# A change to a kernel

A Trainium2 kernel in raw Bass for eight cores. Each change is traced through the code before it is run; then its result is given, and at the end why.

## The inputs

From the reference program:

~~~python
kernel_name = 'mk_macaron_d1_jaxref_1024_ed7284'
def setup_inputs(seed: int = 0):
    np.random.seed(seed)
    _w = jnp.asarray
    def _L0_attn_setup():
        import jax, jax.numpy as jnp
        import numpy as np
        import math
        N, T, D_MODEL = (4, 2048, 1024)
        NHEAD = 16
        HEAD_DIM = D_MODEL // NHEAD
        ROTARY_DIM = 64
        WINDOW = (128, 128)
        ROPE_BASE = 10000.0
        def _rope_cos_sin(seq_len, rotary_dim, dtype):
            inv_freq = 1.0 / ROPE_BASE ** (jnp.arange(0, rotary_dim, 2, dtype=jnp.float32) / rotary_dim)
            t = jnp.arange(seq_len, dtype=jnp.float32)
            freqs = jnp.outer(t, inv_freq)
            return (jnp.cos(freqs).astype(dtype), jnp.sin(freqs).astype(dtype))
        def _apply_rope(x, cos, sin):
            r = ROTARY_DIM
            x_rot, x_pass = (x[..., :r], x[..., r:])
            x1, x2 = (x_rot[..., :r // 2], x_rot[..., r // 2:])
            c = cos[None, :, None, :]
            s = sin[None, :, None, :]
            out = jnp.concatenate([x1 * c - x2 * s, x1 * s + x2 * c], axis=-1)
            return jnp.concatenate([out, x_pass], axis=-1)
        def _sliding_window_bias(seq_len, window, dtype):
            i = jnp.arange(seq_len)[:, None]
            j = jnp.arange(seq_len)[None, :]
            keep = (j - i >= -window[0]) & (j - i <= window[1])
            return jnp.where(keep, jnp.zeros((), dtype), jnp.full((), -jnp.inf, dtype))
        key = jax.random.key(seed)
        k1, k2, k3 = jax.random.split(key, 3)
        x = jax.random.normal(k1, (N, T, D_MODEL), dtype=jnp.float32)
        Wqkv = jax.random.normal(k2, (D_MODEL, 3 * D_MODEL), dtype=jnp.float32) * (1.0 / math.sqrt(D_MODEL))
        Wout = jax.random.normal(k3, (D_MODEL, D_MODEL), dtype=jnp.float32) * (1.0 / math.sqrt(D_MODEL))
        bout = jnp.zeros((D_MODEL,), dtype=jnp.float32)
        return {'x': x, 'Wqkv': Wqkv, 'Wout': Wout, 'bout': bout}
    _L0_attn_in = _L0_attn_setup()
    def _L0_ffn_setup():
        import jax, jax.numpy as jnp
        import numpy as np
        B, S, H, E = (2, 8192, 1024, 8)
        SCALE = 0.5
        key = jax.random.key(seed)
        k1, k2 = jax.random.split(key)
        x = jax.random.normal(k1, (B, S, H), dtype=jnp.float32)
        gate_w = jax.random.normal(k2, (E, H), dtype=jnp.float32) * 0.02
        coeff = SCALE * (1.0 + 0.05 * jnp.arange(E, dtype=jnp.float32))
        expert_w = coeff[:, None, None] * jnp.eye(H, dtype=jnp.float32)
        return {'x': x, 'gate_w': gate_w, 'expert_w': expert_w}
    _L0_ffn_in = _L0_ffn_setup()
    _d = {
        "L0_attn_x": _L0_attn_in["x"],
        "L0_attn_Wqkv": _L0_attn_in["Wqkv"],
        "L0_attn_Wout": _L0_attn_in["Wout"],
        "L0_attn_bout": _L0_attn_in["bout"],
        "L0_ffn_gate_w": _L0_ffn_in["gate_w"],
        "L0_ffn_expert_w": _L0_ffn_in["expert_w"],
    }
    _x0 = _d["L0_attn_x"]
    _d["L0_attn_x"] = jax.random.normal(jax.random.fold_in(jax.random.key(seed), 1), (2, 8192, 1024), dtype=_x0.dtype)
    del _x0
    return _d
~~~

## The kernel

This version passes the check below. Parts that the changes do not touch are left out, as marked.

~~~python
from contextlib import ExitStack
import numpy as np
import concourse.bass as bass
import concourse.mybir as mybir
from concourse.bass_utils import run_bass_kernel_spmd
F32 = mybir.dt.float32
BF16 = mybir.dt.bfloat16
I32 = mybir.dt.int32
U32 = mybir.dt.uint32
AF = mybir.ActivationFunctionType
ALU = mybir.AluOpType
AX = mybir.AxisListType
NEG = -1.0e30
D = 1024
KC = 8
NE = 8
ROT = 32
EPS = 1e-5
OWN = 2048
HALO = 128
T = OWN + 2 * HALO
NT = [T // 128, OWN // 128]
NSL = [NT[0] + 7, NT[1] + 7]
SKIP = 8192
C_ID, C_SWAP, C_TRI, C_IOTA = 0, 128, 256, 384
C_THR = 512
C_E8 = C_THR + 27
C_TT = C_E8 + 8
C_SIDX = C_TT + 18
C_P = C_SIDX + 25
C_N = C_P + 1
HEAD = 12
XR, XTR = 12, 13
SEQ = [[(s, 0) for s in range(HEAD)] + [(s, 1) for s in range(HEAD)]
       + [(s, p) for s in range(HEAD, NSL[0]) for p in range(2)],
       [(s, p) for s in range(NSL[1]) for p in range(2)]]
AT = [{x: i for i, x in enumerate(q)} for q in SEQ]
TURN = [{s: AT[f][(s - 1, 0)] for s in range(1, NSL[f])} for f in range(2)]
STAT = [{s: AT[f][(s - 4, 0)] for s in range(4, NSL[f])} for f in range(2)]
SHIFT = [{s: AT[f][(s - 3, 0)] for s in range(3, NSL[f])} for f in range(2)]
for _s in range(HEAD, NSL[0]):
    TURN[0][_s] = AT[0][(_s - 1, 1)]
    STAT[0][_s] = AT[0][(_s - 3, 0)] if _s >= HEAD + 3 else AT[0][(6 + _s - HEAD + _s - HEAD, 1)]
    SHIFT[0][_s] = STAT[0][_s] + 1
LATE = 5
def turned_at(f, s):
    return XTR - LATE + (s - HEAD) % LATE if f == 0 and s >= HEAD else s % XTR
def turned_user(f, s):
    if f == 0 and s >= HEAD:
        return s - LATE if s >= HEAD + LATE else (XTR - LATE + s - HEAD if s < HEAD + LATE - 1 else None)
    return s - XTR if s >= XTR else None
BATCHES = [[(0, HEAD), (HEAD, NSL[0])], [(0, NSL[1])]]
W1_EARLY = [(0, 0), (0, 1), (0, 2), (0, 3), (0, 6), (0, 7), (1, 0), (1, 1), (1, 2)]
W1_LATE = [(h, k) for h in range(2) for k in range(KC) if (h, k) not in W1_EARLY]
GROUPS = [(0, 4), (4, 4), (8, 4), (12, 4), (16, 2)]
CHUNKS = [(0, 4), (4, 4), (8, 4), (12, 4), (16, 2)]
QRANGE = [(1, 3), (4, 4), (8, 4), (12, 4), (16, 1)]
CHUNK_OF = [c for c, (t0, n) in enumerate(CHUNKS) for _ in range(n)]
MAIN0 = 12
NP = 128
END = MAIN0 + NP + 10
def wout_slot(n):
    return MAIN0 + 8 * (n + 1) + 2
DENSE = {}
for _i in range(8):
    DENSE[_i] = [("v", _i // 2, _i % 2)]
    DENSE[8 + _i] = [("k", 0, _i), ("q", 0, _i)]
for _n in range(16):
    for _h in range(2):
        DENSE[wout_slot(_n) + _h] = [("wo", _n, _h)]
def due(key):
    kind, a, b = key
    if kind == "v":
        return 8 * (a - 2) - 1
    t0 = (CHUNKS if kind == "k" else QRANGE)[a][0]
    return 8 * (t0 - (2 if kind == "k" else 1)) + b - 4
_u = MAIN0 + 4
for _x in sorted([("k", c, d) for c in range(1, 5) for d in range(8)]
                 + [("q", c, d) for c in range(1, 5) for d in range(8)]
                 + [("v", t, h) for t in range(4, 18) for h in range(2)],
                 key=lambda x: (due(x), x)):
    while any(y[0] == "wo" for y in DENSE.get(_u, [])) or len(DENSE.get(_u, [])) >= (
            2 if _u < MAIN0 + 10 or _u >= MAIN0 + 100 else 1):
        _u += 1
    assert _u <= MAIN0 + due(_x), (_u - MAIN0, _x, due(_x))
    DENSE.setdefault(_u, []).append(_x)
D_ORD = {}
for _u in sorted(DENSE):
    for _x in DENSE[_u]:
        D_ORD[_x] = len(D_ORD)
ROPE = {}
for _u in sorted(DENSE):
    for _x in DENSE[_u]:
        if _x[0] in "kq":
            ROPE.setdefault(_u + 1, []).append(_x)
R_ORD = {}
for _u in sorted(ROPE):
    for _x in ROPE[_u]:
        R_ORD[_x] = len(R_ORD)
def span_of(key):
    return (CHUNKS if key[0] == "k" else QRANGE)[key[1]]
LN_AT = [-4, -3, -2, -1, 2, 4, 6, 8] + [MAIN0 + s for s in (8, 13, 18, 23, 30, 37, 45, 53, 66, 76)]
LN_SLOT = {u: t for t, u in enumerate(LN_AT)}
OT_SLOT = {wout_slot(n) - 1: n for n in range(16)}
TB_ORD = {}
for _u in range(-4, END):
    if _u in LN_SLOT:
        TB_ORD[("ln", LN_SLOT[_u])] = len(TB_ORD)
    if _u in OT_SLOT:
        TB_ORD[("ot", OT_SLOT[_u])] = len(TB_ORD)
GT_SLOT = {}
for _n in range(16):
    GT_SLOT[wout_slot(_n) + 3] = ("gt", _n, 0)
    GT_SLOT[wout_slot(_n) + 4] = ("gt", _n, 1)
    GT_SLOT[wout_slot(_n) + 5] = ("gs", _n, 0)
AX_ORD = {}
for _u in range(0, END):
    if _u in GT_SLOT:
        AX_ORD[GT_SLOT[_u]] = len(AX_ORD)
    for _x in ROPE.get(_u, []):
        AX_ORD[_x] = len(AX_ORD)
def chunk_of(key):
    return {"k": key[1], "q": key[1], "v": CHUNK_OF[key[1]], "wo": -1}[key[0]]
def ring_parts(t0, n, ring):
    a = t0 % ring
    m = min(n, ring - a)
    return [(a, m)] + ([(0, n - m)] if n > m else [])
def build_program():
    nc = bass.Bass("TRN2", target_bir_lowering=False)
    x_d = nc.dram_tensor("x", [T, D], F32, kind="ExternalInput").ap()
    xt_d = nc.dram_tensor("xt", [len(GROUPS), 128, KC * 512], F32, kind="ExternalInput").ap()
    wqkv_d = nc.dram_tensor("wqkv", [D, 3 * D], F32, kind="ExternalInput").ap()
    wout_d = nc.dram_tensor("wout", [D, D], F32, kind="ExternalInput").ap()
    bout_d = nc.dram_tensor("bout", [1, D], F32, kind="ExternalInput").ap()
    gw_d = nc.dram_tensor("gw", [128, KC * NE], F32, kind="ExternalInput").ap()
    wexp_d = nc.dram_tensor("wexp", [2, KC, 128, NE * 512], F32, kind="ExternalInput").ap()
    cst_d = nc.dram_tensor("cst", [128, C_N], F32, kind="ExternalInput").ap()
    crep_d = nc.dram_tensor("crep", [128, T], F32, kind="ExternalInput").ap()
    srep_d = nc.dram_tensor("srep", [128, T], F32, kind="ExternalInput").ap()
    biasq_d = nc.dram_tensor("biasq", [128, 3 * 384], F32, kind="ExternalInput").ap()
    out_d = nc.dram_tensor("out", [OWN, D], F32, kind="ExternalOutput").ap()
    x1_d = nc.dram_tensor("x1", [T, D], F32, kind="Internal").ap()
    x2_d = nc.dram_tensor("x2d", [OWN, D], F32, kind="Internal").ap()
    wbf_d = nc.dram_tensor("wexp_bf", [2, KC, 128, NE * 512], BF16, kind="Internal").ap()
    stack = ExitStack()
    def sem(name):
        return stack.enter_context(nc.semaphore(name))
    def ring(name, n):
        return [sem(f"{name}{i}") for i in range(n)]
# ... lines 150 to 153 left out
    s_w0 = ring("ld_w0_", 2)
    s_wk, s_wq, s_wv, s_wo = ring("ld_wk", 2), ring("ld_wq", 2), sem("ld_wv"), sem("ld_wo")
    s_rp = ring("ld_rope", 2)
    s_lx = ring("ld_x1n", 4)
    s_x1b = ring("ld_x1", 2)
    s_x2st = ring("st_x2_", 2)
# ... lines 160 to 180 left out
    s_xta = sem("slot_evicted")
    s_mm = sem("slot_matmul")
    s_ep = sem("half_added")
    s_bar = sem("phase_end")
# ... lines 185 to 194 left out
    s_ax = sem("aux_matmul")
    s_axev = sem("aux_evicted")
    s_ro = sem("rope_done")
    s_sc = sem("scores")
    s_mx = sem("masked_max")
    s_ex = sem("exps")
# ... lines 201 to 205 left out
    s_act = sem("act_self")
    A0 = 16512
    def at(name, off, shape, dt):
        return nc.alloc_sbuf_tensor_at(name, shape, dt, offset=A0 + off)
    w_k = [[at(f"w_{p}_{k}", p * 65536 + k * 8192, [128, NE * 512], BF16)
            for k in range(KC)] for p in range(2)]
    w_at = [[A0 + p * 65536 + k * 8192 for k in range(KC)] for p in range(2)]
    xs = [at(f"xs{i}", 131072 + i * 4096, [128, D], F32) for i in range(XR)]
    xTs = [at(f"xTs{i}", 180224 + i * 2048, [128, D], BF16) for i in range(XTR)]
    def xt_of(f, s):
        return xTs[turned_at(f, s)]
    def xn_of(f, s):
        return xTs[XTR - LATE + (s + 1 - HEAD) % LATE if f == 0 and s >= HEAD else (s + 1) % XTR]
    xtg = [at(f"xtg{i}", 131072 + i * 16384, [128, KC * 512], F32) for i in range(3)]
    scg = [at(f"scg{i}", 192512 + i * 2048, [128, 512], F32) for i in range(2)]
    ones_f = at("ones_f", 196608, [128, 128], F32)
    stage_c = at("stage_c", 197120, [128, 256], F32)
    so = 180224
    oh = at("oh", so, [128, 144], BF16)
    eq = at("eq", so + 288, [128, 144], F32)
    cum = at("cum", so + 864, [128, 144], F32)
    exc = at("exc", so + 1440, [128, 144], F32)
    pr_ = at("pr_", so + 2016, [128, 144], F32)
    ge = at("ge", so + 2592, [128, 18 * 26], F32)
    sel = at("sel", so + 4480, [128, 18 * 128], BF16)
# ... lines 231 to 247 left out
    qq = at("qq", 138560, [128, KC * 1024], BF16)
    wo = at("wo", 154944, [128, KC * D], BF16)
    lb = [at(f"lb{i}", 171328 + i * 2048, [128, D], BF16) for i in range(2)]
    pp = [at(f"pp{i}", 175424 + i * 1536, [128, 768], BF16) for i in range(2)]
# ... lines 252 to 259 left out
    def keep(name, n, dt, size):
        off = top[0]
        top[0] += (n * size + 31) // 32 * 32
        return at(name, off, [128, n], dt)
    cst = keep("cst_sb", C_N - 256, F32, 4)
    idb = keep("idb", 128, BF16, 2)
    swp = keep("swp", 128, BF16, 2)
    tri = keep("tri", 128, BF16, 2)
# ... lines 268 to 288 left out
    def cs(col, n):
        o = col if col < 128 else col - 256
        return cst[:, o:o + n]
    ident = cs(C_ID, 128)
    with ExitStack() as ps:
        big = ps.enter_context(nc.psum_tensor("big", [128, 2048], F32))
        pg = ps.enter_context(nc.psum_tensor("pg", [128, 512], F32))
        srt = ps.enter_context(nc.psum_tensor("srt", [128, 512], F32))
        ptx = [ps.enter_context(nc.psum_tensor(f"ptx{i}", [128, 1024], BF16)) for i in range(2)]
    with ExitStack() as ps:
        p_s = ps.enter_context(nc.psum_tensor("p_s", [128, 1024], F32))
        p_t = ps.enter_context(nc.psum_tensor("p_t", [128, 1024], BF16))
        p_o = ps.enter_context(nc.psum_tensor("p_o", [128, 512], F32))
        p_d = ps.enter_context(nc.psum_tensor("p_d", [128, 1024], F32))
        p_a = ps.enter_context(nc.psum_tensor("p_a", [128, 512], F32))
        p_b = ps.enter_context(nc.psum_tensor("p_b", [128, 1024], BF16))
# ... lines 305 to 308 left out
    def dense_ready(key):
        n = D_ORD[key]
        return s_df[n % 2], n // 2 + 1
    def stores_of(total, n, i):
        return (total - i + n - 1) // n
    def rows_moved(f, s):
        return (f * stores_of(NSL[0], XR, s % XR) + s // XR + 1) * 16
    SL = [0, NSL[0]]
    HS = [0, 2 * NSL[0]]
    def tensor_program(t):
        def sort(f):
            n = NT[f] * NE
            t.wait_ge(s_oh, f + 1)
            t.matmul(srt[:, 0:n], tri[:], oh[:, 0:n], start=True, stop=True)
            t.matmul(srt[:, 144:144 + n], onb[:], oh[:, 0:n],
                     start=True, stop=True).then_inc(s_rk, 1)
            t.wait_ge(s_sel, f + 1)
            m = 2 * NSL[f]
            for tt in range(NT[f]):
                mm = t.matmul(pg[:, 0:m], sel[:, tt * 128:(tt + 1) * 128],
# ... lines 329 to 331 left out
        def expert(reg):
            v = t.snap(reg, donate=True, min_val=0, max_val=7 * 512)
            twice = t.compute_val(v * 2)
            t.free_register(reg)
            return v, twice
        def expert_matmul(v, p, k, dst, lhsT):
            adr = t.compute_val(v * 2 + w_at[p][k])
            mm = t.matmul(dst, lhsT, w_k[p][k][:, bass.ds(v, 512)],
                          start=k == 0, stop=k == KC - 1)
            t.free_register(adr.val)
            return mm
        def slots(f):
# ... lines 344 to 347 left out
            def turn(s):
                t.wait_ge(s_xn, SL[f] + s + 1)
                if s >= 2:
                    t.wait_ge(s_xta, SL[f] + s - 1)
                for k in range(KC):
                    mm = t.transpose(ptx[s % 2][:, k * 128:(k + 1) * 128],
                                     xn_of(f, s)[:, k * 128:(k + 1) * 128], idb[:])
                mm.then_inc(s_xt, 1)
# ... lines 356 to 358 left out
            for n, (s, p) in enumerate(SEQ[f]):
# ... lines 360 to 369 left out
                if n >= 4:
                    t.wait_ge(s_ep, HS[f] + n - 3)
                for k in range(KC):
                    mm = expert_matmul(vals[s][0], p, k, big[:, (n % 4) * 512:(n % 4 + 1) * 512],
                                       xt_of(f, s)[:, k * 128:(k + 1) * 128])
                mm.then_inc(s_mm, 1)
            for v, twice in vals:
                t.free_register(twice.val)
# ... lines 378 to 383 left out
        def token_scores(g):
            t.wait_ge(s_gev, g + 1)
            t0, m = GROUPS[g]
            for i in range(m):
                mm = t.transpose(pg[:, (t0 + i) * NE:(t0 + i + 1) * NE],
                                 scg[g % 2][0:NE, i * 128:(i + 1) * 128], ident[0:NE, 0:NE])
            mm.then_inc(s_pg, 1)
# ... lines 391 to 405 left out
        slots(0)
        t.wait_ge(s_ep, HS[1])
        t.drain().then_inc(s_bar, 1)
        t.wait_ge(s_bar, nb_all)
        def scores(j):
            n, hp = j // 8, j % 8
            qt = n + 1
            need = [R_ORD[("q", CHUNK_OF[qt], hp)]] + [
                R_ORD[("k", CHUNK_OF[x], hp)] for x in (qt - 1, qt, qt + 1)]
            t.wait_ge(s_ro, max(need) + 1)
            if j:
                t.wait_ge(s_ex, 2 * j)
            qp = qt % 8
            for h in range(2):
                done = 0
                for (a, m) in ring_parts(qt - 1, 3, 12):
                    mm = t.matmul(p_s[:, h * 512 + done * 128: h * 512 + (done + m) * 128],
                                  qq3[64 * h:64 * h + 64, hp, qp * 128:(qp + 1) * 128],
                                  kk3[64 * h:64 * h + 64, hp, a * 128:(a + m) * 128],
                                  start=True, stop=True)
                    done += m
            mm.then_inc(s_sc, 1)
        def turn_p(j):
            t.wait_ge(s_ex, 2 * j + 2)
            if j:
                t.wait_ge(s_ptev, j)
            for i in range(6):
                mm = t.transpose(p_t[:, i * 128:(i + 1) * 128],
                                 pp[j % 2][:, i * 128:(i + 1) * 128], idb[:])
            mm.then_inc(s_tr, 1)
        def weigh(j):
# ... lines 437 to 439 left out
            og = 3 * n + hp // 3
            if hp % 3 == 0 and og:
                t.wait_ge(s_on, og)
            if hp == 0:
# ... lines 444 to 453 left out
        def dense(key):
# ... lines 455 to 457 left out
            if n >= 2:
                t.wait_ge(s_df[r], n // 2)
            if kind == "wo":
                t.wait_ge(s_tbev, TB_ORD[("ot", a)] + 1)
                if a == 0:
                    t.wait_ge(s_wo, 16)
                for k in range(KC):
                    mm = t.matmul(p_d[:, r * 512:(r + 1) * 512], oT[:, k * 128:(k + 1) * 128],
                                  wo[:, k * D + b * 512: k * D + (b + 1) * 512],
                                  start=k == 0, stop=k == KC - 1)
            elif kind == "v":
# ... lines 469 to 472 left out
                for k in range(KC):
                    mm = t.matmul(p_d[:, r * 512:(r + 1) * 512],
                                  xnT[c % 2][:, k * 512 + p0: k * 512 + p0 + 128],
                                  wv[:, k * D + b * 512: k * D + (b + 1) * 512],
                                  start=k == 0, stop=k == KC - 1)
            else:
                t0, m = span_of(key)
                f0 = (t0 - CHUNKS[a][0]) * 128
                t.wait_ge(s_tbev, TB_ORD[("ln", t0 + m - 1)] + 1)
                if kind == "k":
                    t.wait_ge(s_wk[b // 4], 16)
                    wt = wk
                else:
                    t.wait_ge(s_wq[b // 4], 16)
                    wt = wq
                for k in range(KC):
# ... lines 489 to 493 left out
        def swap(key):
            m = span_of(key)[1]
            t.wait_ge(*dense_ready(key))
            if AX_ORD[key]:
                t.wait_ge(s_axev, AX_ORD[key])
            t.matmul(p_a[:, 0:m * 128], swp[:], raw[R_ORD[key] % 4][:, 0:m * 128],
                     start=True, stop=True).then_inc(s_ax, 1)
        def turn_ln(x):
            t.wait_ge(s_nm, x + 1)
            if TB_ORD[("ln", x)]:
                t.wait_ge(s_tbev, TB_ORD[("ln", x)])
            for k in range(KC):
                mm = t.transpose(p_b[:, k * 128:(k + 1) * 128],
                                 lb[x % 2][:, k * 128:(k + 1) * 128], idb[:])
            mm.then_inc(s_tb, 1)
        def turn_o(n):
            t.wait_ge(s_on, 3 * (n + 1))
            t.wait_ge(s_tbev, TB_ORD[("ot", n)])
            for k in range(KC):
                mm = t.transpose(p_b[:, k * 128:(k + 1) * 128], oo[:, k * 128:(k + 1) * 128], idb[:])
            mm.then_inc(s_tb, 1)
        def gate2(key):
            kind, n, h = key
            t.wait_ge(s_axev, AX_ORD[key])
            if kind == "gt":
                t.wait_ge(*dense_ready(("wo", n, h)))
                for k in range(4):
                    mm = t.transpose(p_a[:, k * 128:(k + 1) * 128],
                                     x2[n % 2][:, (4 * h + k) * 128:(4 * h + k + 1) * 128], ident)
            else:
                for k in range(KC):
                    mm = t.matmul(p_a[:, 0:NE], x2T[k // 4][:, (k % 4) * 128:(k % 4 + 1) * 128],
                                  gwc[:, k * NE:(k + 1) * NE], start=k == 0, stop=k == KC - 1)
            mm.then_inc(s_ax, 1)
        for u in range(-4, END):
            j = u - MAIN0
            if 0 <= j + 1 < NP:
                scores(j + 1)
            if u in LN_SLOT:
                turn_ln(LN_SLOT[u])
            if u in OT_SLOT:
                turn_o(OT_SLOT[u])
            if u in GT_SLOT:
                gate2(GT_SLOT[u])
            for key in DENSE.get(u, []):
                dense(key)
            for key in ROPE.get(u, []):
                swap(key)
            if 0 <= j < NP:
                turn_p(j)
            if 0 <= j - 1 < NP:
                weigh(j - 1)
        t.wait_ge(s_axev, len(AX_ORD))
        t.drain().then_inc(s_bar, 1)
        t.wait_ge(s_bar, 2 * nb_all)
        sort(1)
        slots(1)
    def vector_program(v):
        made = [0]
        def mine(ins):
            ins.then_inc(s_dve, 1)
            made[0] += 1
        def settled():
            v.wait_ge(s_dve, made[0])
        def sort(f):
            n, sl = NT[f], NSL[f]
            sc = sc_all[:, 0:n * NE].rearrange("p (t e) -> p t e", e=NE)
            e3 = eq[:, 0:n * NE].rearrange("p (t e) -> p t e", e=NE)
# ... lines 562 to 570 left out
            settled()
            mine(v.tensor_reduce(n18[:, 0:n], e3, AX.X, ALU.min))
            settled()
            v.tensor_tensor(oh3, e8, n18[:, 0:n][:, :, None].broadcast_to((128, n, NE)),
# ... lines 575 to 606 left out
            mine(v.tensor_scalar(eof[:, 0:sl], sm8[:, 32:32 + sl], 7.0, 512.0,
                                 ALU.min, ALU.mult))
            mine(v.tensor_tensor(exc3, exc3, sm8[:, 0:8][:, :, None].broadcast_to((128, NE, n)),
                                 ALU.add))
# ... lines 611 to 644 left out
        def stats(src, dst):
            mine(v.bn_stats(bst[:, 0:6], src[:, 0:512]))
            mine(v.bn_stats(bst[:, 6:12], src[:, 512:1024]))
            settled()
            return v.bn_aggr(dst, bst[:, 0:12])
        def slots(f):
            def row_stats(s):
                v.wait_ge(s_g[s % XR], rows_moved(f, s))
                settled()
                if SL[f] + s:
                    v.wait_ge(s_st, SL[f] + s)
                stats(xs[s % XR], smv[:, 2 * s:2 * s + 2]).then_inc(s_st, 1)
            def row_shifts(s):
                v.wait_ge(s_rs, SL[f] + s + 1)
                mine(v.scalar_tensor_tensor(snb[:, s:s + 1], smv[:, 2 * s:2 * s + 1], -1.0,
                                            srs[:, s:s + 1], ALU.mult, ALU.mult))
                mine(v.tensor_scalar(sat[:, s:s + 1], srs[:, s:s + 1], 0.5, 1.0,
                                     ALU.mult, ALU.add))
                settled()
                v.tensor_scalar(sbt[:, s:s + 1], snb[:, s:s + 1], 0.5, None,
                                ALU.mult).then_inc(s_ab, 1)
# ... lines 666 to 671 left out
            for n, (s, p) in enumerate(SEQ[f]):
                if n in stat_at and stat_at[n] < HEAD:
                    row_stats(stat_at[n])
                if n in shift_at:
                    row_shifts(shift_at[n])
                if n in stat_at and stat_at[n] >= HEAD:
                    row_stats(stat_at[n])
                if p == 0:
                    v.wait_ge(s_t, SL[f] + s + 1)
                v.wait_ge(s_mm, HS[f] + n + 1)
                half = xs[s % XR][:, p * 512:(p + 1) * 512]
                v.scalar_tensor_tensor(half, big[:, (n % 4) * 512:(n % 4 + 1) * 512], 0.5, half,
# ... lines 684 to 688 left out
        v.wait_ge(s_cst, 64)
        mine(v.tensor_copy(idb[:], ident))
        mine(v.tensor_copy(swp[:], stage_c[:, 0:128]))
        mine(v.tensor_copy(tri[:], stage_c[:, 128:256]))
# ... lines 693 to 695 left out
        v.tensor_tensor(gwc[:].rearrange("p (k e) -> p k e", e=NE),
                        gw_raw[:].rearrange("p (k e) -> p k e", e=NE),
                        gsum[:][:, None, :].broadcast_to((128, KC, NE)),
                        ALU.subtract).then_inc(s_con, 1)
        v.wait_ge(s_pg, len(GROUPS))
        mine(v.tensor_copy(sc_all[:, 0:NT[0] * NE], pg[:, 0:NT[0] * NE]))
        sort(0)
# ... lines 703 to 706 left out
        def masked_max(j):
            qt = j // 8 + 1
            var = 1 if qt == 1 else (2 if qt == 16 else 0)
            edge = msk[:, var * 384:(var + 1) * 384]
            v.wait_ge(s_sc, j + 1)
            if j == 0:
                v.wait_ge(s_msk, 16)
            for h in range(2):
                i = 2 * (j % 2) + h
                sc = p_s[:, h * 512:h * 512 + 384]
                v.tensor_tensor_reduce(sc, sc, edge, 1.0, -NEG, ALU.add, ALU.min,
                                       mxn[:, i:i + 1]).then_inc(s_mx, 1)
        def norm_o(j):
            n, hp = j // 8, j % 8
            if hp not in (2, 5, 7):
                return
            h0 = hp // 3 * 6
            m = 2 * (hp + 1) - h0
            v.wait_ge(s_pv, j + 1)
            if hp == 2 and n:
                v.wait_ge(s_tb, TB_ORD[("ot", n - 1)] + 1)
            o3 = p_o[:, 0:m * 65].rearrange("p (h c) -> p h c", c=65)
# ... lines 729 to 735 left out
        def lift(key):
# ... lines 737 to 739 left out
            if kind == "v":
# ... lines 741 to 744 left out
                v.tensor_copy(vv4[:, a % 10, 8 * b:8 * b + 8, 0:64],
                              p_d[:, r * 512:(r + 1) * 512].rearrange("p (h c) -> p h c", c=64)
                              ).then_inc(s_df[r], 1)
            if kind == "wo":
                v.wait_ge(s_dn, n + 1)
                v.wait_ge(s_xb, a + 1)
# ... lines 751 to 753 left out
        def rotate(key):
# ... lines 755 to 762 left out
            v.wait_ge(s_t1, i + 1)
            v.tensor_tensor(rr, p_a[:, 0:w_], rsn[c % 2][:, f0:f0 + w_], ALU.mult
                            ).then_inc(s_axev, 1)
            if kind == "k":
                dst = kk3[:, d, t0 % 12 * 128:t0 % 12 * 128 + w_]
                if last >= 12:
                    v.wait_ge(s_sc, 8 * (last - 11))
            else:
                dst = qq3[:, d, t0 % 8 * 128:t0 % 8 * 128 + w_]
                if last >= 8:
                    v.wait_ge(s_sc, 8 * (last - 8))
            v.wait_ge(s_axev, AX_ORD[key] + 1)
            v.tensor_tensor(dst, t1[i % 3][:, 0:w_], rr, ALU.add).then_inc(s_ro, 1)
        def shift1(x):
            v.wait_ge(s_r1, x + 1)
            v.scalar_tensor_tensor(nbt[:, x:x + 1], mv[:, 2 * x:2 * x + 1], -1.0,
                                   rst[:, x:x + 1], ALU.mult, ALU.mult).then_inc(s_nb, 1)
        stat1_at = {LN_AT[x] - 4: x for x in range(18)}
        shift1_at = {LN_AT[x] - 3: x for x in range(18)}
        for u in range(-14, END):
            j = u - MAIN0
            if 0 <= j + 1 < NP:
                masked_max(j + 1)
            if u in GT_SLOT and GT_SLOT[u][0] == "gs":
                n = GT_SLOT[u][1]
                v.wait_ge(s_ax, AX_ORD[GT_SLOT[u]] + 1)
                v.tensor_copy(sc_all[:, n * NE:(n + 1) * NE], p_a[:, 0:NE]).then_inc(s_axev, 1)
            if u in stat1_at:
                x = stat1_at[u]
                v.wait_ge(s_lx[x % 4], 16 * (x // 4 + 1))
                settled()
                if x:
                    v.wait_ge(s_mv, x)
                stats(lx[x % 4], mv[:, 2 * x:2 * x + 2]).then_inc(s_mv, 1)
            if u in shift1_at:
                shift1(shift1_at[u])
            for key in DENSE.get(u, []):
                lift(key)
            for key in ROPE.get(u, []):
                rotate(key)
            if 0 <= j - 1 < NP:
                norm_o(j - 1)
        v.wait_ge(s_axev, len(AX_ORD))
        settled()
        v.drain().then_inc(s_bar, 1)
# ... lines 808 to 810 left out
    def scalar_program(s):
        made = [0]
        def rstd(var, dst, sm_in, cnt, sm_out):
            s.wait_ge(sm_in, cnt)
            i = made[0] % 2
            if made[0] >= 1:
                s.wait_ge(s_act, made[0])
            s.activation(lnv[:, i:i + 1], var, AF.Ln, bias=epsc[:, 0:1]).then_inc(s_act, 1)
            made[0] += 1
            s.wait_ge(s_act, made[0])
            s.activation(dst, lnv[:, i:i + 1], AF.Exp, scale=-0.5).then_inc(sm_out, 1)
        def slots(f):
            def row_rstd(i):
                if lo <= i < hi:
                    rstd(smv[:, 2 * i + 1:2 * i + 2], srs[:, i:i + 1], s_st, SL[f] + i + 1, s_rs)
            def row_norm(i):
                if not lo <= i < hi:
                    return
                s.wait_ge(s_ab, SL[f] + i + 1)
                if turned_user(f, i + 1) is not None and (f or i + 1 != HEAD):
                    s.wait_ge(s_mm, HS[f] + AT[f][(turned_user(f, i + 1), 1)] + 1)
                s.activation(xn_of(f, i)[:], xs[i % XR][:], AF.Identity, bias=snb[:, i:i + 1],
                             scale=srs[:, i:i + 1]).then_inc(s_xn, 1)
            def lift_slot(i):
                if not lo <= i < hi:
                    return
                s.wait_ge(s_xt, SL[f] + i + 1)
                if f == 0 and i == HEAD:
                    s.wait_ge(s_mm, HS[f] + AT[f][(turned_user(f, i), 1)] + 1)
                s.copy(xt_of(f, i)[:], ptx[i % 2][:]).then_inc(s_xta, 1)
            for lo, hi in BATCHES[f]:
                if lo:
                    row_rstd(lo)
                    row_norm(lo)
                    for i in range(lo, hi):
                        row_rstd(i + 1)
                        lift_slot(i)
                        row_norm(i + 1)
                    continue
                for i in range(lo - 3, hi):
                    row_rstd(i + 3)
# ... lines 852 to 862 left out
        def exps(j):
            if j >= 2:
                s.wait_ge(s_tr, j - 1)
            for h in range(2):
                i = 2 * (j % 2) + h
                s.wait_ge(s_mx, 2 * j + h + 1)
                s.activation(pp[j % 2][:, h * 384:(h + 1) * 384],
                             p_s[:, h * 512: h * 512 + 384], AF.Exp,
                             bias=mxn[:, i:i + 1], scale=-1.0).then_inc(s_ex, 1)
        def lift_p(j):
            s.wait_ge(s_tr, j + 1)
            if j >= 2:
                s.wait_ge(s_pv, j - 1)
            s.copy(pT[j % 2][:], p_t[:, 0:768]).then_inc(s_ptev, 1)
        def lift_raw(key):
            kind, a, b = key
            if kind not in "kq":
                return
            n, i, m = D_ORD[key], R_ORD[key], span_of(key)[1]
            r = n % 2
            s.wait_ge(s_dn, n + 1)
            if i >= 4:
                s.wait_ge(s_ro, i - 3)
            s.activation(raw[i % 4][:, 0:m * 128], p_d[:, r * 512: r * 512 + m * 128], AF.Copy,
                         scale=-0.125 if kind == "q" else 1.0).then_inc(s_df[r], 1)
        def lift_ln(x):
            c = CHUNK_OF[x]
            p0 = (x - CHUNKS[c][0]) * 128
            s.wait_ge(s_tb, TB_ORD[("ln", x)] + 1)
            if c >= 2:
                s.wait_ge(s_dn, max(D_ORD[y] for y in D_ORD if chunk_of(y) == c - 2) + 1)
            s.copy(xnT[c % 2][:].rearrange("p (k t) -> p k t", t=512)[:, :, p0:p0 + 128],
                   p_b[:].rearrange("p (k t) -> p k t", t=128)).then_inc(s_tbev, 1)
        def lift_o(n):
            s.wait_ge(s_tb, TB_ORD[("ot", n)] + 1)
            if n:
                s.wait_ge(s_dn, D_ORD[("wo", n - 1, 1)] + 1)
            s.copy(oT[:], p_b[:]).then_inc(s_tbev, 1)
        def lift_gt(key):
            kind, n, h = key
            if kind != "gt":
                return
            s.wait_ge(s_ax, AX_ORD[key] + 1)
            s.copy(x2T[h][:], p_a[:]).then_inc(s_axev, 1)
        def norm1(x):
            s.wait_ge(s_nb, x + 1)
            if x >= 2:
                s.wait_ge(s_tb, TB_ORD[("ln", x - 2)] + 1)
            s.activation(lb[x % 2][:], lx[x % 4][:], AF.Identity, bias=nbt[:, x:x + 1],
                         scale=rst[:, x:x + 1]).then_inc(s_nm, 1)
        rstd1_at = {LN_AT[x] - 4: x for x in range(18)}
        norm1_at = {LN_AT[x] - 2: x for x in range(18)}
        for u in range(-14, END):
            j = u - MAIN0
            if u in GT_SLOT:
                lift_gt(GT_SLOT[u])
            if 0 <= j + 1 < NP:
                exps(j + 1)
            if u in LN_SLOT:
                lift_ln(LN_SLOT[u])
            if u in OT_SLOT:
                lift_o(OT_SLOT[u])
            for key in DENSE.get(u, []):
                lift_raw(key)
            if u in rstd1_at:
                x = rstd1_at[u]
                rstd(mv[:, 2 * x + 1:2 * x + 2], rst[:, x:x + 1], s_mv, x + 1, s_r1)
            if u in norm1_at:
                norm1(norm1_at[u])
            if 0 <= j < NP:
                lift_p(j)
        s.drain().then_inc(s_bar, 1)
        s.wait_ge(s_bar, 2 * nb_all)
        slots(1)
    def pool_program(g):
        bound = [g.to_reg(NT[f] * 128 - 1) for f in range(2)]
        src_d, dst_d = [x_d, x2_d], [x1_d, out_d]
        def load_w0(p, k):
            g.dma_start(w_k[p][k][:], wexp_d[p, k]).then_inc(s_w0[p], 16)
        def clear(f):
            for i in range(XR):
                g.memset(xs[i][:], 0.0).then_inc(s_mem, 1)
            g.wait_ge(s_mem, (f + 1) * XR)
        def gather(f, s):
            if s >= XR:
                g.wait_ge(s_sct[s % XR], rows_moved(f, s - XR))
            g.indirect_dma_start(xs[s % XR][:], None, src_d[f][:, :],
                                 bass.IndirectOffsetOnAxis(ap=idx[:, s:s + 1], axis=0),
                                 bounds_check=bound[f], oob_is_err=False
                                 ).then_inc(s_g[s % XR], 16)
        def scale_rows(f, s):
            g.wait_ge(s_ab, SL[f] + s + 1)
            g.wait_ge(s_xn, SL[f] + s + 1)
            g.tensor_scalar(xs[s % XR][:], xs[s % XR][:], sat[:, s:s + 1], sbt[:, s:s + 1],
                            ALU.mult, ALU.add).then_inc(s_t, 1)
        def scatter(f, s):
            g.wait_ge(s_ep, HS[f] + AT[f][(s, 1)] + 1)
            g.indirect_dma_start(dst_d[f][:, :],
                                 bass.IndirectOffsetOnAxis(ap=idx[:, s:s + 1], axis=0),
                                 xs[s % XR][:], None,
                                 bounds_check=bound[f], oob_is_err=False
                                 ).then_inc(s_sct[s % XR], 16)
        def load_wv(q):
            g.dma_start(wv[:, 2 * q * D:2 * (q + 1) * D].rearrange("p (k f) -> p k f", f=D),
                        wqkv_d[2 * q * 128:2 * (q + 1) * 128, 2 * D:3 * D].rearrange(
                            "(k p) f -> p k f", p=128)).then_inc(s_wv, 16)
        def load_qk(wt, c0, h, sm_):
            g.dma_start(wt[:].rearrange("p (k f) -> p k f", f=D)[:, :, h * 512:(h + 1) * 512],
                        wqkv_d[:, c0 + h * 512:c0 + (h + 1) * 512].rearrange(
                            "(k p) f -> p k f", p=128)).then_inc(sm_, 16)
        g.wait_ge(s_xg[1], 16)
        for k in range(KC):
            load_w0(0, k)
        g.wait_ge(s_gm, len(GROUPS))
        clear(0)
        g.wait_ge(s_idx, 1)
        for s in range(HEAD):
            gather(0, s)
        for k in range(KC):
            load_w0(1, k)
        for s in range(HEAD):
            scale_rows(0, s)
        lead = 2
        for s in range(lead):
            scatter(0, s)
        for i in range(NSL[0] - HEAD):
            if lead + i < HEAD + 1:
                scatter(0, lead + i)
            gather(0, HEAD + i)
            if i >= 5:
                scale_rows(0, HEAD + i - 5)
            if i >= 6 and i % 2 == 0:
                load_wv(i // 2 - 3)
        for s in range(NSL[0] - 5, NSL[0]):
            scale_rows(0, s)
            scatter(0, s - 7)
        for s in range(NSL[0] - 7, NSL[0]):
            scatter(0, s)
        for s in range(XR):
            g.wait_ge(s_sct[s], stores_of(NSL[0], XR, s) * 16)
        g.memset(pad[:], 0.0).then_inc(s_bar, 1)
        g.wait_ge(s_bar, nb_all)
        def rope_table(c):
            t0, m = CHUNKS[c]
            if c >= 2:
                g.wait_ge(s_ro, max(R_ORD[("k", c - 2, 7)], R_ORD[("q", c - 2, 7)]) + 1)
            for tab, src in ((rc, crep_d), (rsn, srep_d)):
                g.dma_start(tab[c % 2][:, 0:m * 128], src[:, t0 * 128:(t0 + m) * 128]
                            ).then_inc(s_rp[c % 2], 16)
        def add_bias(n):
            if n == 0:
                g.wait_ge(s_bo, 16)
            g.wait_ge(s_x1b[n % 2], 16 * (n // 2 + 1))
            g.tensor_tensor(x2[n % 2][:], x2[n % 2][:], bout[:], ALU.add).then_inc(s_xb, 1)
        def cosine(key):
            kind, c, d = key
            if kind not in "kq":
                return
            t0, m = span_of(key)
            f0 = (t0 - CHUNKS[c][0]) * 128
            i = R_ORD[key]
            g.wait_ge(*dense_ready(key))
            g.wait_ge(s_rp[c % 2], 32 * (c // 2 + 1))
            if i >= 3:
                g.wait_ge(s_ro, i - 2)
            g.tensor_tensor(t1[i % 3][:, 0:m * 128], raw[i % 4][:, 0:m * 128],
                            rc[c % 2][:, f0:f0 + m * 128], ALU.mult).then_inc(s_t1, 1)
        rope_table(0)
        g.wait_ge(s_lx[3], 16)
        for h in range(2):
            load_qk(wk, 1024, h, s_wk[h])
            load_qk(wq, 0, h, s_wq[h])
        g.dma_start(msk[:], biasq_d[:, :]).then_inc(s_msk, 16)
        rope_table(1)
        g.dma_start(bout[:], bout_d.broadcast_to((128, D))).then_inc(s_bo, 16)
        table_at = {MAIN0 + 20: 2, MAIN0 + 52: 3, MAIN0 + 84: 4}
        bias_at = {wout_slot(n) - 2: n for n in range(16)}
        for u in range(0, END):
            if u == 4:
                g.dma_start(wo[:].rearrange("p (k f) -> p k f", f=D),
                            wout_d.rearrange("(k p) f -> p k f", p=128)).then_inc(s_wo, 16)
            for key in DENSE.get(u, []):
                cosine(key)
            if u in table_at:
                rope_table(table_at[u])
            if u in bias_at:
                add_bias(bias_at[u])
            if MAIN0 <= u < MAIN0 + 64 and u % 4 == 0:
                i = (u - MAIN0) // 4
                g.dma_start(wbf_d[i // KC, i % KC], wexp_d[i // KC, i % KC]).then_inc(s_wcv, 16)
        g.drain().then_inc(s_bar, 1)
# ... lines 1054 to 1058 left out
        for s in range(5):
            gather(1, s)
        done = 0
        for s in range(NSL[1]):
            for _ in range(2):
                if done < s - 1:
                    scatter(1, done)
                    done += 1
            if s + 5 < NSL[1]:
                gather(1, s + 5)
            scale_rows(1, s)
        for s in range(done, NSL[1]):
            scatter(1, s)
        for s in range(XR):
            g.wait_ge(s_sct[s], (stores_of(NSL[0], XR, s) + stores_of(NSL[1], XR, s)) * 16)
    def sync_program(p):
        p.dma_start(gw_raw[:], gw_d[:, :]).then_inc(s_cst, 16)
        p.dma_start(cst[:, 0:128], cst_d[:, 0:128]).then_inc(s_cst, 16)
        p.dma_start(cst[:, 128:C_N - 256], cst_d[:, 384:C_N]).then_inc(s_cst, 16)
        p.dma_start(stage_c[:], cst_d[:, 128:384]).then_inc(s_cst, 16)
        for g, (t0, m) in enumerate(GROUPS):
            if g >= 3:
                p.wait_ge(s_gm, g - 2)
            p.dma_start(xtg[g % 3][:, 0:KC * m * 128], xt_d[g, :, 0:KC * m * 128]
                        ).then_inc(s_xg[g % 3], 16)
        p.drain().then_inc(s_bar, 1)
        p.wait_ge(s_bar, nb_all)
        def load_n(x):
            if x >= 4:
                p.wait_ge(s_nm, x - 3)
            p.dma_start(lx[x % 4][:], x1_d[x * 128:(x + 1) * 128, :]).then_inc(s_lx[x % 4], 16)
        def load_x1(n):
            if n >= 2:
                p.wait_ge(s_x2st[n % 2], 16 * (n // 2))
                p.wait_ge(s_ax, AX_ORD[("gt", n - 2, 1)] + 1)
            p.dma_start(x2[n % 2][:], x1_d[(n + 1) * 128:(n + 2) * 128, :]
                        ).then_inc(s_x1b[n % 2], 16)
        def store_x2(n):
            for h in range(2):
                p.wait_ge(*dense_ready(("wo", n, h)))
            p.dma_start(x2_d[n * 128:(n + 1) * 128, :], x2[n % 2][:]).then_inc(s_x2st[n % 2], 16)
        def load_w1(h, k):
            p.dma_start(w_k[h][k][:], wbf_d[h, k]).then_inc(s_w1[h], 16)
        load_at = {LN_AT[x] - 6: x for x in range(18)}
        loadx1_at = {wout_slot(n) - 4: n for n in range(16)}
        store2_at = {wout_slot(n) + 2: n for n in range(16)}
        for u in range(-14, END):
            if u in load_at:
                load_n(load_at[u])
            if u in loadx1_at:
                load_x1(loadx1_at[u])
            if u in store2_at:
                store_x2(store2_at[u])
            if u == MAIN0 + 110:
                p.wait_ge(s_wcv, 16 * 2 * KC)
                p.wait_ge(s_ro, len(R_ORD))
                p.wait_ge(s_dn, max(D_ORD[k] for k in D_ORD if k[0] != "wo") + 1)
                p.wait_ge(s_nm, 18)
                for h, k in W1_EARLY:
                    load_w1(h, k)
        p.drain().then_inc(s_bar, 1)
        p.wait_ge(s_bar, 2 * nb_all)
        for h, k in W1_LATE:
            load_w1(h, k)
    pad = keep("pad", 8, F32, 4)
    gw_raw = keep("gw_raw", KC * NE, F32, 4)
    assert A0 + top[0] <= nc.sbuf_usable_end, top[0]
    with nc.Block() as block:
        @block.tensor
        def _(t):
            tensor_program(t)
        @block.vector
        def _(v):
            vector_program(v)
        @block.scalar
        def _(s):
            scalar_program(s)
        @block.gpsimd
        def _(g):
            pool_program(g)
        @block.sync
        def _(p):
            sync_program(p)
# ... lines 1142 to 1157 left out
def make_band_bias(left_edge, right_edge):
    i = np.arange(128)[:, None]
    j = np.arange(384)[None, :]
    band = np.where((j >= i) & (j <= i + 256), 0.0, -NEG).astype(np.float32)
    first = band.copy()
    if left_edge:
        first[:, 0:128] = -NEG
    last = band.copy()
    if right_edge:
        last[:, 256:384] = -NEG
    return np.ascontiguousarray(np.concatenate([band, first, last], axis=1))
def make_rope(positions):
    inv = 1.0 / (10000.0 ** (np.arange(0, ROT * 2, 2, dtype=np.float32)
                             / (ROT * 2)))
    fr = positions[None, :].astype(np.float32) * inv[:, None]
    c = np.cos(fr).astype(np.float32)
    s = np.sin(fr).astype(np.float32)
    crep = np.ascontiguousarray(np.concatenate([c, c, c, c], axis=0))
    srep = np.ascontiguousarray(np.concatenate([-s, s, -s, s], axis=0))
    return crep, srep
def transposed_groups(xe):
    out = np.zeros((len(GROUPS), 128, KC * 512), dtype=np.float32)
    for g, (t0, m) in enumerate(GROUPS):
        out[g, :, 0:KC * m * 128] = xe[t0 * 128:(t0 + m) * 128].reshape(
            m * 128, KC, 128).transpose(2, 1, 0).reshape(128, KC * m * 128)
    return out
def core_inputs(x_seq, seq_start, seq_len):
    xe = np.zeros((T, D), dtype=np.float32)
    xe[HALO:HALO + OWN] = x_seq[seq_start:seq_start + OWN]
    left_edge = seq_start < HALO
    if not left_edge:
        xe[0:HALO] = x_seq[seq_start - HALO:seq_start]
    right_edge = seq_start + OWN + HALO > seq_len
    if not right_edge:
        xe[HALO + OWN:] = x_seq[seq_start + OWN:seq_start + OWN + HALO]
    pos = np.arange(seq_start - HALO, seq_start + OWN + HALO)
    crep, srep = make_rope(pos)
    return xe, crep, srep, make_band_bias(left_edge, right_edge)
def kernel(L0_attn_x, L0_attn_Wqkv, L0_attn_Wout, L0_attn_bout,
# ... lines 1197 to 1209 left out
    B_, S, _ = x.shape
# ... lines 1211 to 1228 left out
~~~

## The check

Each version is built for the chip and then run in the instruction-level simulator with its race detector on. The run must end, and the outputs must be finite and agree with the reference within bounds. A version can fail by a data race, a semaphore race, a deadlock, NaN or inf, wrong values, a read of memory that it has not written, or a refusal by the build. The simulator fills memory that was never written with NaN and refuses most reads of bytes that still belong to an earlier tile.

## Change 1, to the kernel above

~~~diff
--- before.py
+++ after.py
@@ -44,10 +44,10 @@
     SHIFT[0][_s] = STAT[0][_s] + 1
 LATE = 5
 def turned_at(f, s):
-    return XTR - LATE + (s - HEAD) % LATE if f == 0 and s >= HEAD else s % XTR
+    return XTR - LATE + (s - HEAD - 1) % LATE if f == 0 and s >= HEAD else s % XTR
 def turned_user(f, s):
     if f == 0 and s >= HEAD:
-        return s - LATE if s >= HEAD + LATE else (XTR - LATE + s - HEAD if s < HEAD + LATE - 1 else None)
+        return s - LATE if s >= HEAD + LATE else (XTR - LATE + s - HEAD - 1 if s > HEAD else None)
     return s - XTR if s >= XTR else None
 BATCHES = [[(0, HEAD), (HEAD, NSL[0])], [(0, NSL[1])]]
 W1_EARLY = [(0, 0), (0, 1), (0, 2), (0, 3), (0, 6), (0, 7), (1, 0), (1, 1), (1, 2)]
@@ -80,7 +80,7 @@
                  + [("v", t, h) for t in range(4, 18) for h in range(2)],
                  key=lambda x: (due(x), x)):
     while any(y[0] == "wo" for y in DENSE.get(_u, [])) or len(DENSE.get(_u, [])) >= (
-            2 if _u < MAIN0 + 10 or _u >= MAIN0 + 100 else 1):
+            2 if _u < MAIN0 + 10 else 1):
         _u += 1
     assert _u <= MAIN0 + due(_x), (_u - MAIN0, _x, due(_x))
     DENSE.setdefault(_u, []).append(_x)
@@ -99,7 +99,7 @@
         R_ORD[_x] = len(R_ORD)
 def span_of(key):
     return (CHUNKS if key[0] == "k" else QRANGE)[key[1]]
-LN_AT = [-4, -3, -2, -1, 2, 4, 6, 8] + [MAIN0 + s for s in (8, 13, 18, 23, 30, 37, 45, 53, 66, 76)]
+LN_AT = [-1, 1, 3, 5, 12, 13, 14, 15] + [MAIN0 + s for s in (8, 13, 18, 23, 30, 37, 45, 53, 66, 76)]
 LN_SLOT = {u: t for t, u in enumerate(LN_AT)}
 OT_SLOT = {wout_slot(n) - 1: n for n in range(16)}
 TB_ORD = {}
@@ -119,6 +119,8 @@
         AX_ORD[GT_SLOT[_u]] = len(AX_ORD)
     for _x in ROPE.get(_u, []):
         AX_ORD[_x] = len(AX_ORD)
+FILL = [u for u in range(MAIN0 + 100, MAIN0 + NP + 8)
+        if not (u in DENSE or u in GT_SLOT or u in ROPE)]
 def chunk_of(key):
     return {"k": key[1], "q": key[1], "v": CHUNK_OF[key[1]], "wo": -1}[key[0]]
 def ring_parts(t0, n, ring):
@@ -215,7 +217,7 @@
     def xt_of(f, s):
         return xTs[turned_at(f, s)]
     def xn_of(f, s):
-        return xTs[XTR - LATE + (s + 1 - HEAD) % LATE if f == 0 and s >= HEAD else (s + 1) % XTR]
+        return xTs[XTR - LATE + (s - HEAD) % LATE if f == 0 and s >= HEAD else (s + 1) % XTR]
     xtg = [at(f"xtg{i}", 131072 + i * 16384, [128, KC * 512], F32) for i in range(3)]
     scg = [at(f"scg{i}", 192512 + i * 2048, [128, 512], F32) for i in range(2)]
     ones_f = at("ones_f", 196608, [128, 128], F32)
@@ -525,10 +527,17 @@
                     mm = t.matmul(p_a[:, 0:NE], x2T[k // 4][:, (k % 4) * 128:(k % 4 + 1) * 128],
                                   gwc[:, k * NE:(k + 1) * NE], start=k == 0, stop=k == KC - 1)
             mm.then_inc(s_ax, 1)
+        def keep_clock(u):
+            t.wait_ge(s_axev, sum(1 for x in GT_SLOT if x < u)
+                      + sum(len(ROPE[x]) for x in ROPE if x < u))
+            for i in range(4):
+                t.matmul(p_a[:, 0:512], idb[:], wo[:, 0:512], start=True, stop=True)
         for u in range(-4, END):
             j = u - MAIN0
             if 0 <= j + 1 < NP:
                 scores(j + 1)
+            if u in FILL:
+                keep_clock(u)
             if u in LN_SLOT:
                 turn_ln(LN_SLOT[u])
             if u in OT_SLOT:
@@ -777,8 +786,8 @@
             v.wait_ge(s_r1, x + 1)
             v.scalar_tensor_tensor(nbt[:, x:x + 1], mv[:, 2 * x:2 * x + 1], -1.0,
                                    rst[:, x:x + 1], ALU.mult, ALU.mult).then_inc(s_nb, 1)
-        stat1_at = {LN_AT[x] - 4: x for x in range(18)}
-        shift1_at = {LN_AT[x] - 3: x for x in range(18)}
+        stat1_at = {LN_AT[x] - (4 if x >= 4 else 2): x for x in range(18)}
+        shift1_at = {LN_AT[x] - (3 if x >= 4 else 2): x for x in range(18)}
         for u in range(-14, END):
             j = u - MAIN0
             if 0 <= j + 1 < NP:
@@ -835,8 +844,6 @@
                 if not lo <= i < hi:
                     return
                 s.wait_ge(s_xt, SL[f] + i + 1)
-                if f == 0 and i == HEAD:
-                    s.wait_ge(s_mm, HS[f] + AT[f][(turned_user(f, i), 1)] + 1)
                 s.copy(xt_of(f, i)[:], ptx[i % 2][:]).then_inc(s_xta, 1)
             for lo, hi in BATCHES[f]:
                 if lo:
@@ -910,7 +917,7 @@
                 s.wait_ge(s_tb, TB_ORD[("ln", x - 2)] + 1)
             s.activation(lb[x % 2][:], lx[x % 4][:], AF.Identity, bias=nbt[:, x:x + 1],
                          scale=rst[:, x:x + 1]).then_inc(s_nm, 1)
-        rstd1_at = {LN_AT[x] - 4: x for x in range(18)}
+        rstd1_at = {LN_AT[x] - (4 if x >= 4 else 2): x for x in range(18)}
         norm1_at = {LN_AT[x] - 2: x for x in range(18)}
         for u in range(-14, END):
             j = u - MAIN0
@@ -980,23 +987,26 @@
             gather(0, s)
         for k in range(KC):
             load_w0(1, k)
+        gather(0, HEAD)
         for s in range(HEAD):
             scale_rows(0, s)
         lead = 2
         for s in range(lead):
             scatter(0, s)
-        for i in range(NSL[0] - HEAD):
-            if lead + i < HEAD + 1:
-                scatter(0, lead + i)
+        for i in range(1, NSL[0] - HEAD):
+            scatter(0, lead + i - 1)
             gather(0, HEAD + i)
             if i >= 5:
                 scale_rows(0, HEAD + i - 5)
             if i >= 6 and i % 2 == 0:
                 load_wv(i // 2 - 3)
+        done = lead + NSL[0] - HEAD - 1
         for s in range(NSL[0] - 5, NSL[0]):
             scale_rows(0, s)
-            scatter(0, s - 7)
-        for s in range(NSL[0] - 7, NSL[0]):
+            while done < s - 2:
+                scatter(0, done)
+                done += 1
+        for s in range(done, NSL[0]):
             scatter(0, s)
         for s in range(XR):
             g.wait_ge(s_sct[s], stores_of(NSL[0], XR, s) * 16)
@@ -1027,11 +1037,12 @@
                 g.wait_ge(s_ro, i - 2)
             g.tensor_tensor(t1[i % 3][:, 0:m * 128], raw[i % 4][:, 0:m * 128],
                             rc[c % 2][:, f0:f0 + m * 128], ALU.mult).then_inc(s_t1, 1)
-        rope_table(0)
-        g.wait_ge(s_lx[3], 16)
+        g.wait_ge(s_lx[2], 16)
         for h in range(2):
             load_qk(wk, 1024, h, s_wk[h])
             load_qk(wq, 0, h, s_wq[h])
+            if h == 0:
+                rope_table(0)
         g.dma_start(msk[:], biasq_d[:, :]).then_inc(s_msk, 16)
         rope_table(1)
         g.dma_start(bout[:], bout_d.broadcast_to((128, D))).then_inc(s_bo, 16)
@@ -1086,6 +1097,8 @@
         def load_n(x):
             if x >= 4:
                 p.wait_ge(s_nm, x - 3)
+            if x == 4:
+                p.wait_ge(s_wq[0], 16)
             p.dma_start(lx[x % 4][:], x1_d[x * 128:(x + 1) * 128, :]).then_inc(s_lx[x % 4], 16)
         def load_x1(n):
             if n >= 2:
@@ -1109,13 +1122,14 @@
                 load_x1(loadx1_at[u])
             if u in store2_at:
                 store_x2(store2_at[u])
-            if u == MAIN0 + 110:
+            if u == MAIN0 + 119:
                 p.wait_ge(s_wcv, 16 * 2 * KC)
                 p.wait_ge(s_ro, len(R_ORD))
                 p.wait_ge(s_dn, max(D_ORD[k] for k in D_ORD if k[0] != "wo") + 1)
                 p.wait_ge(s_nm, 18)
-                for h, k in W1_EARLY:
-                    load_w1(h, k)
+            if 0 <= u - (MAIN0 + 119) < len(W1_EARLY):
+                p.wait_ge(s_sc, min(u - MAIN0 + 1, NP))
+                load_w1(*W1_EARLY[u - (MAIN0 + 119)])
         p.drain().then_inc(s_bar, 1)
         p.wait_ge(s_bar, 2 * nb_all)
         for h, k in W1_LATE:
~~~

### Trace

1. The diff, hunk by hunk.
- `turned_at`, `turned_user`, `xn_of`: the late ring of `xTs` (entries 8 to 12) is rotated by one.
- `DENSE` filler: one item per unit from `MAIN0 + 100` on, instead of two.
- `LN_AT`: the first eight entries move later.
- `FILL` and `keep_clock`: new matmuls into `p_a`, reading `idb` and `wo`, after a wait on `s_axev`.
- `stat1_at`, `shift1_at`, `rstd1_at`: offset 2 for x < 4.
- `lift_slot`: the `s_mm` wait at i == HEAD is removed.
- Pool phase 0: `gather(0, HEAD)` moves ahead of `scale_rows` and all scatters; the scatter loop is reshaped.
- Pool phase 1: `rope_table(0)` moves after the first weight loads; the wait becomes `s_lx[2]`.
- Sync: `load_n(4)` waits on `s_wq[0]`; the `W1_EARLY` loads are spread from `MAIN0 + 119`.

2. The `xTs` ring, NSL[0] = 25. New `turned_at(0, s)` gives 12→12, 13→8, 14→9, 15→10, 16→11, 17→12. `xn_of(0, 11)` is `xTs[12]` and `xn_of(0, 12)` is `xTs[8]`, so `xn_of(s)` equals the home of s + 1. `turned_user` gives None for 12, 8 to 11 for 13 to 16, and s − 5 beyond. For the last trip, `row_norm(24)` uses turned_user(25) = 20: both map to index 10, and `AT[0][(20, 1)]` exists.

3. Does `lift_slot(12)` lose a needed wait? It writes `xTs[12]`, which held no transposed slot among 0 to 11 (they use entries 0 to 11). Its earlier content is the normalized slot 11, read by `turn(11)`. The lift waits `s_xt` at 13, the increment of `turn(12)`. The Trainium skill's page on TensorE says matmuls complete in program order, and a transpose is a matmul there, so `turn(11)` is finished. Closed.

4. The `DENSE` assertion at build. Items to place: 32 k, 32 q, 28 v = 92. Units 16 to 21 take two each, 12 in all; afterwards six units out of eight are free (`wo` takes 22 + 8n and 23 + 8n). The other 80 fill thirteen groups of six and two more, ending at unit 129, relative 117. The last item is q(4, 7), due 8·15 + 7 − 4 = 123. An earlier tight place: twenty items are due by relative 27, the twentieth landing at 21. For chunk 2, 44 items are due by 59, the last at 53. For chunk 3, 68 are due by 91, the last at 85. The assertion holds.

5. The new `LN_AT`. Loads run at −7, −5, −3, −1, 6, 7, 8, 9; statistics at −3, −1, 1, 3, then 8 to 11. No keys collide. Dense v(1) at unit 2 needs row tile 1, turned at 1; v(3) at 6 needs tile 3, turned at 5; k chunk 1 starts at 16 and needs tile 7, turned at 15. For x < 4 the statistics and shift share a unit; Vector issues the statistics first, Scalar's `rstd` answers through `s_r1`, then `shift1` runs. No cycle there.

6. The moved gather. Pool's queue now reads: gathers 0 to 11, eight `load_w0(1, k)`, `gather(0, HEAD)`, twelve `scale_rows`, then `scatter(0, 0)`. HEAD is 12 and `XR, XTR = 12, 13`, which the diff leaves alone. In `gather`:
`if s >= XR: g.wait_ge(s_sct[s % XR], rows_moved(f, s - XR))`.
With s = 12 this holds: the semaphore is `s_sct[0]` and the value is rows_moved(0, 0) = (0 + 0 // 12 + 1)·16 = 16.

7. Who could raise `s_sct[0]` to 16? In the printed code only `scatter` ends in `.then_inc(s_sct[s % XR], 16)`, and only Pool calls it. The first call for slot 0 is `for s in range(lead): scatter(0, s)`, which stands below the new `gather(0, HEAD)`. Before the wait Pool has issued only loads, memsets and gathers, which increment `s_w0`, `s_mem` and `s_g`. `s_sct[0]` is therefore 0 when the wait is reached.

8. Can Pool run past its own wait? `g.wait_ge` is an instruction on Pool's one stream, and each engine has one program counter by the Trainium skill's overview; the scatter that would release it comes later in that stream. The wait never ends. Earlier waits before it can be met: `s_xg[1]`, `s_gm`, the twelve `s_mem` increments and `s_idx` come from the other engines' preparation or from Pool's own memsets. Should one of these fail to arrive, the program would stall as well.

9. Knock-on: Pool never reaches `scale_rows(0, 0)`, so `s_t` stays at 0. Vector stops at `v.wait_ge(s_t, SL[f] + s + 1)` for slot 0, `s_ep` stays at 0, and Tensor stops at `t.wait_ge(s_ep, HS[f] + n - 3)` for n = 4. Sync stands at `s_bar`. The previous order issued `scatter(0, 0)` to `scatter(0, 2)` before `gather(0, 12)`, which met the same wait.

10. Was the gather meant for a free buffer? `xs[12 % 12]` is `xs[0]`, still holding slot 0's unscaled rows, so the wait is a true dependency. The list `xs` has twelve entries ending at 131072 + 49152 = 180224, where `xTs` starts; there is no thirteenth buffer.

11. The rest, briefly. The reshaped scatters cover all slots: 0, 1, then 2 to 13, then `done` = 14 up to 24. `keep_clock` waits for every earlier `p_a` eviction, since `AX_ORD` numbers units in order; its operands are BF16 with 512 FP32 columns, one bank. The early weight loads write within bytes 0 to 131072, while `wo` begins at 154944, so the new reads of `wo` do not meet them. Some of `slots`, `dense` and `rotate` is left out.

12. Weighing: the only fault found is the wait in step 6, met on every schedule, in phase 0 on every core, before any output row is scattered. No race found in the changed places precedes it, and the build assertion holds. The forecast is a deadlock, with Pool waiting for a scatter behind it in its own queue.

Verdict before the run: it deadlocks (chance of passing: 2 in 100).

### Result

The version deadlocked.

~~~text
DeadlockException: Deadlock detected!
simulate(): machine quiescent with 5 timeline(s) still parked — deadlock:
  Core 0: PL waits for an instruction of its own.
  Core 0: PL is stuck at I-12914 (EventSemaphore, just before kernel.py:956): scattered0 (Sem139) is 0 and must be >= 16. PL I-12953 (DMACopy, kernel.py:967) would add 16, but comes 39 instructions after this wait, on the same engine; 4 more instructions would add to it.
  Core 0: ACT is stuck at I-10888 (EventSemaphore, just before kernel.py:827): row_stats (Sem162) is 5 and must be >= 6. DVE I-8531 (BNStatsAggregate, kernel.py:658) would add 1, but comes 9 instructions after I-8522, where DVE is stuck; 42 more instructions would add to it.
  Core 0: DVE is stuck at I-8522 (EventSemaphore, just before kernel.py:692): rows_scaled (Sem166) is 0 and must be >= 1. PL I-12918 (TensorScalarPtr, kernel.py:963) would add 1, but comes 4 instructions after I-12914, where PL is stuck; 47 more instructions would add to it.
  Core 0: PE is stuck at I-439 (EventSemaphore, just before kernel.py:355): rows_normed (Sem165) is 4 and must be >= 5. ACT I-10894 (Activation, kernel.py:841) would add 1, but comes 6 instructions after I-10888, where ACT is stuck; 43 more instructions would add to it.
  Core 0: SP is stuck at I-13663 (EventSemaphore, just before kernel.py:1102): phase_end (Sem171) is 1 and must be >= 5. PL I-13081 (Memset, kernel.py:1013) would add 1, but comes 167 instructions after I-12914, where PL is stuck; 8 more instructions would add to it.
~~~

## Trying a fix

Steps 6 to 8 found it: PL I-12914 is the `s_sct[0]` wait of `gather(0, HEAD)`, 0 against 16, and I-12953 is `scatter(0, 0)`, 39 instructions behind. The repair must issue that scatter first; step 10 rules out a thirteenth buffer.

~~~diff
--- before.py
+++ after.py
@@ -988,5 +988,4 @@
         for k in range(KC):
             load_w0(1, k)
-        gather(0, HEAD)
         for s in range(HEAD):
             scale_rows(0, s)
@@ -994,4 +993,5 @@
         for s in range(lead):
             scatter(0, s)
+        gather(0, HEAD)
         for i in range(1, NSL[0] - HEAD):
             scatter(0, lead + i - 1)
~~~

`scatter(0, 0)` and `scatter(0, 1)` now precede the gather. They need `s_ep` at 13 and 14, while Vector first needs slot 12 at n = 18, so no cycle remains. Gathers 13 to 24 each follow the scatter that frees their buffer, and all 25 slots are scattered once. The remaining risk is a fault hidden later: the rotated `xTs` ring, the moved `LN_AT` units or the `keep_clock` matmuls, whose printed waits hold on paper. Chance of passing: 86 in 100.

The patched version passed the check.

The run confirms that the patched version ends without a race and with outputs inside the bounds; it was not run on a chip. The patch cures the fault, since the reuse wait on `xs[0]` stays and its scatter is issued first. It gives up the gather ahead of the twelve `scale_rows`, but keeps it one scatter earlier than in the original kernel. No other printed gather needs mending. The other hunks ran together.

## Why change 1 failed

A wait cannot be met by an increment issued behind it in the same stream; the code and the message give this rule. Before the change, scatters 0, 1 and 2 were issued ahead of the gather of slot 12, so its wait on `xs[0]` could be met. A chip would hang too; the Trainium skill's page on debugging hangs lists unsatisfiable semaphore waits as a cause.

The trace in hindsight. Steps 6 to 8 decided it: the value 16, the sole source of the increment, and the position of `scatter(0, 0)` behind the wait. Step 9 is false in one place: "Tensor stops at `t.wait_ge(s_ep, HS[f] + n - 3)` for n = 4". PE stops earlier, at `t.wait_ge(s_xn, SL[f] + s + 1)` in `turn(4)`; `TURN[0][4]` is AT of (3, 0), which is 3. ACT had stopped because Vector, parked on `s_t` for slot 0, never computed the statistics of row 5. The rest of the change (the ring rotation of steps 2 and 3, the moved units, `keep_clock`, the spread weight loads) is kept by the patched version and ran to completion there, together and not hunk by hunk.

To carry over. When a gather into a ring buffer is moved earlier on its engine's queue, evaluate its slot-reuse wait with real numbers and check that the scatter raising that semaphore is still issued before it on that same queue.
